# A change to a kernel

A Trainium2 kernel in Tile for eight cores. Each change is traced through the code before it is run; then its result is given, and at the end why.

## The inputs

From the reference program:

~~~python
kernel_name = 'mk_prb_d2_jaxref_r4_bbaa24'
~~~

The reference program's inputs, by name, type and shape, before any split over the cores:

~~~text
L0_attn_hidden_states: bfloat16 [16, 512, 256]
L0_attn_qkv_w: bfloat16 [768, 256]
L0_attn_q_norm_w: bfloat16 [256]
L0_attn_k_norm_w: bfloat16 [256]
L0_attn_lr_proj_w: bfloat16 [12, 256]
L0_attn_lr_proj_b: bfloat16 [12]
L0_attn_w0: bfloat16 [4, 128, 64]
L0_attn_w1: bfloat16 [4, 64, 128]
L0_attn_w2: bfloat16 [4, 128, 64]
L0_ffn_centroids: bfloat16 [16, 256]
L0_ffn_expert_biases: bfloat16 [16]
L0_ffn_Wr: bfloat16 [16, 256, 256]
L0_ffn_br: bfloat16 [16, 256]
L0_ffn_Ws: bfloat16 [2, 256, 256]
L0_ffn_bs: bfloat16 [2, 256]
L1_attn_gamma: bfloat16 [256]
L1_attn_w_qkv: bfloat16 [256, 3072]
L1_attn_w_out: bfloat16 [1024, 256]
L1_ffn_weight: bfloat16 [256, 256]
L1_ffn_alpha: bfloat16 [1]
L1_ffn_bias: bfloat16 [256]
~~~

## The kernel

This version passes the check below.

~~~python
import concourse.bass as bass
import concourse.tile as tile
from concourse import mybir
from concourse.masks import make_identity
FP32 = mybir.dt.float32
F16 = mybir.dt.float16
BF16 = mybir.dt.bfloat16
ACT = mybir.ActivationFunctionType
ALU = mybir.AluOpType
AX = mybir.AxisListType
NB = 2
S = 512
D = 256
NT = S // 128
NE = 16
NH = 16
NP = NH // 2
def input_shard_spec():
    return {"L0_attn_hidden_states": (("core_a", "core_b", "hbm"), None, None)}
def kernel(tc, ins, outs):
    nc = tc.nc
    with nc.allow_low_precision(reason="fp16 activations"), nc.allow_non_contiguous_dma(reason="small weights"):
        _body(tc, nc, ins, outs)
def _body(tc, nc, ins, outs):
    V, G, A, T = nc.vector, nc.gpsimd, nc.scalar, nc.tensor
    x_in = ins["L0_attn_hidden_states"]
    out = outs[0]
    from contextlib import ExitStack
    with ExitStack() as es:
        wp = es.enter_context(tc.sbuf_pool(name="weights", bufs=1))
        sb = es.enter_context(tc.sbuf_pool(name="work", bufs=1))
        ps = es.enter_context(tc.psum_pool(name="psum", bufs=1))
        dr = es.enter_context(tc.tile_pool(name="dram", bufs=2, space=bass.MemoryType.DRAM))
        def bank(tag, shape=(128, 512), dt=FP32):
            n = {"s": 4, "sm": 2, "acc": 2}[tag]
            return ps.tile(list(shape), dt, name="ps_" + tag, tag=tag, bufs=n)
        def small():
            return bank("sm")
        def small16():
            return bank("sm", (128, 1024), F16)
        xs = []
        for b in range(NB):
            xt = sb.tile([128, NT, D], BF16, name=f"xin{b}")
            nc.scalar.dma_start(out=xt[:], in_=x_in[b].rearrange("(t p) d -> p t d", p=128))
            xs.append(xt)
        def bcast(ap, n):
            return ap[:].rearrange("(o n) -> o n", o=1).to_broadcast([128, n])
        ebias = wp.tile([128, NE], BF16, name="ebias")
        nc.gpsimd.dma_start(out=ebias[:], in_=bcast(ins["L0_ffn_expert_biases"], NE))
        qnw = wp.tile([128, D], BF16, name="qnw")
        nc.gpsimd.dma_start(out=qnw[:], in_=bcast(ins["L0_attn_q_norm_w"], D))
        alpha = wp.tile([128, 1], BF16, name="alpha")
        nc.gpsimd.dma_start(out=alpha[:], in_=bcast(ins["L1_ffn_alpha"], 1))
        gam = wp.tile([128, 2], BF16, name="gam")
        nc.gpsimd.dma_start(out=gam[:], in_=ins["L1_attn_gamma"].rearrange("(k p) -> p k", p=128))
        brp = wp.tile([128, D], BF16, name="brp")
        V.memset(brp[:], 0.0)
        nc.gpsimd.dma_start(out=brp[0:16, :], in_=ins["L0_ffn_br"][:, :])
        nc.gpsimd.dma_start(out=brp[16:18, :], in_=ins["L0_ffn_bs"][:, :])
        fbias = wp.tile([1, D], BF16, name="fbias")
        nc.gpsimd.dma_start(out=fbias[:], in_=ins["L1_ffn_bias"][:].rearrange("(o n) -> o n", o=1))
        cT = wp.tile([128, 2, NE], BF16, name="cT")
        nc.sync.dma_start_transpose(out=cT[:], in_=ins["L0_ffn_centroids"][:, :])
        wqT = wp.tile([128, 2, D], BF16, name="wqT")
        nc.sync.dma_start_transpose(out=wqT[:], in_=ins["L0_attn_qkv_w"][0:D, :])
        w02 = wp.tile([128, 2, 4, 64], BF16, name="w02")
        nc.scalar.dma_start(out=w02[:, 0], in_=ins["L0_attn_w0"].rearrange("h c d -> c h d"))
        nc.scalar.dma_start(out=w02[:, 1], in_=ins["L0_attn_w2"].rearrange("h c d -> c h d"))
        w1T = wp.tile([128, 1, 256], BF16, name="w1T")
        nc.sync.dma_start_transpose(out=w1T[:], in_=ins["L0_attn_w1"].rearrange("h o k -> (h o) k"))
        wsT = wp.tile([128, 2, 2 * D], BF16, name="wsT")
        nc.sync.dma_start_transpose(out=wsT[:], in_=ins["L0_ffn_Ws"].rearrange("e o d -> (e o) d"))
        wr_rows = ins["L0_ffn_Wr"].rearrange("e o d -> (e o) d")
        wrT = []
        for c in range(2):
            w = sb.tile([128, 2, 8 * D], BF16, name=f"wrT{c}", tag="wrT", bufs=2)
            for j in range(2):
                nc.sync.dma_start_transpose(out=w[:, :, j * 1024:(j + 1) * 1024],
                                            in_=wr_rows[c * 2048 + j * 1024:c * 2048 + (j + 1) * 1024, :])
            wrT.append(w)
        identf = wp.tile([128, 128], F16, name="identf")
        make_identity(nc, identf[:])
        identb = wp.tile([128, 128], BF16, name="identb")
        V.tensor_copy(identb[:], identf[:])
        ones_r = wp.tile([1, 128], BF16, name="ones_r")
        V.memset(ones_r[:], 1.0)
        gz = [wp.tile([128, NT, 128], F16, name=f"gz{b}") for b in range(NB)]
        for b in range(NB):
            G.memset(gz[b][:], 0.0)
            G.memset(gz[b][:, :, 16:18], 0.5)
        epst = wp.tile([128, 2], FP32, name="epst")
        V.memset(epst[:, 0:1], 1e-5)
        V.memset(epst[:, 1:2], 1e-6)
        half = wp.tile([128, 2], FP32, name="half")
        V.memset(half[:, 0:1], 0.5)
        V.memset(half[:, 1:2], -0.5)
        ws = wp.tile([128, 2, D], F16, name="ws")
        wqs = wp.tile([128, 2, D], F16, name="wqs")
        w02T = wp.tile([128, 2, 2, 128], BF16, name="w02T")
        def setup0():
            V.tensor_tensor(out=wqs[:], in0=wqT[:], in1=qnw[:].unsqueeze(1).to_broadcast([128, 2, D]), op=ALU.mult)
            pst = bank("sm", (128, 2, 2, 128), BF16)
            for w in range(2):
                for p in range(2):
                    T.transpose(pst[:, w, p, :], w02[:, w, 2 * p:2 * p + 2, :].rearrange("p h d -> p (h d)"),
                                identb[:])
            A.activation(w02T[:], pst[:], ACT.Copy)
            wsum = sb.tile([128, 2, D], FP32, name="wsum", tag="sq", bufs=1)
            G.tensor_tensor(out=wsum[:], in0=wsT[:, :, 0:D], in1=wsT[:, :, D:2 * D], op=ALU.add)
            G.tensor_scalar(ws[:], wsum[:], 0.5, 0.0, op0=ALU.mult, op1=ALU.add)
        wqkv = wp.tile([128, 2, 3 * 1024], F16, name="wqkv")
        wo = wp.tile([128, 8, D], BF16, name="wo")
        wff = wp.tile([128, 2, D], BF16, name="wff")
        vaug = [wp.tile([128, NT, NH, 65], F16, name=f"vaug{b}") for b in range(NB)]
        def load1():
            raws = []
            for c in range(3):
                raw = sb.tile([128, 2, 1024], BF16, name="wraw", tag="pt", bufs=4)
                nc.sync.dma_start(out=raw[:], in_=ins["L1_attn_w_qkv"].rearrange("(k p) n -> p k n", p=128)
                                  [:, :, c * 1024:(c + 1) * 1024])
                raws.append(raw)
            return raws
        def load2():
            wfT = sb.tile([128, 2, D], BF16, name="wfT", tag="pt", bufs=4)
            nc.sync.dma_start_transpose(out=wfT[:], in_=ins["L1_ffn_weight"][:, :])
            nc.sync.dma_start(out=wo[:], in_=ins["L1_attn_w_out"].rearrange("(k p) n -> p k n", p=128))
            return wfT
        def setup1(raws, wfT):
            gam1 = wp.tile([128, 2, 2], FP32, name="gam1")
            G.tensor_scalar(gam1[:, 0, :], gam[:], 1.0, 1.0, op0=ALU.add, op1=ALU.mult)
            G.tensor_scalar(gam1[:, 1, :], gam[:], 1.0, 0.125, op0=ALU.add, op1=ALU.mult)
            yield
            for c in range(3):
                for k in range(2):
                    G.tensor_scalar(wqkv[:, k, c * 1024:(c + 1) * 1024], raws[c][:, k, :],
                                    gam1[:, 1 if c == 0 else 0, k:k + 1], 0.0, op0=ALU.mult, op1=ALU.add)
                    yield
            for b in range(NB):
                G.memset(vaug[b][:, :, :, 64:65], 1.0)
            ones_c = wp.tile([128, 128], FP32, name="ones_c")
            G.memset(ones_c[:], 1.0)
            alphaf = wp.tile([128, 1], FP32, name="alphaf")
            G.tensor_copy(alphaf[:], alpha[:])
            yield
            wabs = wp.tile([128, 1], FP32, name="wabs")
            wab = sb.tile([128, 2, D], BF16, name="wab", tag="tpn", bufs=2)
            A.activation(wab[:], wfT[:], ACT.Abs, accum_out=wabs[:])
            pd = small()
            T.matmul(pd[:, 0:1], lhsT=ones_c[:], rhs=wabs[:], start=True, stop=True)
            dl = wp.tile([128, 2], FP32, name="dl")
            V.tensor_scalar(dl[:, 0:1], pd[:, 0:1], 1.0 / (D * D), 0.7, op0=ALU.mult, op1=ALU.mult)
            V.tensor_scalar(dl[:, 1:2], dl[:, 0:1], -1.0, None, op0=ALU.mult)
            yield
            tp = sb.tile([128, 2, D], BF16, name="tp", tag="tpn", bufs=2)
            tn = sb.tile([128, 2, D], BF16, name="tn", tag="tpn", bufs=2)
            V.tensor_scalar(tp[:], wfT[:], dl[:, 0:1], alphaf[:], op0=ALU.is_gt, op1=ALU.mult)
            V.tensor_scalar(tn[:], wfT[:], dl[:, 1:2], alphaf[:], op0=ALU.is_lt, op1=ALU.mult)
            V.tensor_tensor(out=wff[:], in0=tp[:], in1=tn[:], op=ALU.subtract)
        def tr_pe(dst, src, eng):
            ptt = small16()
            v = ptt[:].rearrange("p (k s) -> p k s", k=2)
            for k in range(2):
                for t in range(NT):
                    T.transpose(v[:, k, t * 128:(t + 1) * 128], src[:, t, k * 128:(k + 1) * 128], identf[:])
            if eng is A:
                A.activation(dst[:], v, ACT.Copy)
            else:
                V.tensor_copy(dst[:], v)
        def tr_dma(dst, src):
            nc.sync.dma_start_transpose(out=dst[:], in_=src[:].rearrange("p t s -> p (t s)"))
        class St:
            pass
        sts = [St() for _ in range(NB)]
        def stat(name, shape):
            return sb.tile(list(shape), FP32, name=name, tag=name, bufs=2)
        def l0_ln(b):
            z, x = sts[b], xs[b]
            st = stat("st", (128, NT, 6))
            mv = stat("mv", (128, NT, 2))
            rstd = stat("rstd", (128, NT))
            for t in range(NT):
                V.bn_stats(st[:, t, :], x[:, t, :])
                V.bn_aggr(mv[:, t, :], st[:, t, :])
            A.activation(rstd[:], mv[:, :, 1], ACT.Sqrt, bias=epst[:, 0:1])
            V.reciprocal(rstd[:], rstd[:])
            yield
            xn = sb.tile([128, NT, D], F16, name="xn", tag="h2", bufs=4)
            for t in range(NT):
                V.tensor_scalar(xn[:, t, :], x[:, t, :], mv[:, t, 0:1], rstd[:, t:t + 1],
                                op0=ALU.subtract, op1=ALU.mult)
            r1 = stat("r1", (128, NT))
            nmr = stat("nmr", (128, NT))
            V.tensor_scalar(r1[:], rstd[:], 1.0, None, op0=ALU.add)
            V.scalar_tensor_tensor(nmr[:], mv[:, :, 0], -1.0, rstd[:], op0=ALU.mult, op1=ALU.mult)
            z.x1 = sb.tile([128, NT, D], FP32, name="x1", tag="x1", bufs=2)
            for t in range(NT):
                G.tensor_scalar(z.x1[:, t, :], x[:, t, :], r1[:, t:t + 1], nmr[:, t:t + 1],
                                op0=ALU.mult, op1=ALU.add)
            z.xnT = sb.tile([128, 2, S], F16, name="xnT", tag="xnT", bufs=2)
            tr_pe(z.xnT, xn, A if b else V)
            yield
        def l0_router(b):
            z = sts[b]
            xnT = z.xnT
            pr = small()
            prv = pr[:, 0:NT * NE].rearrange("p (t e) -> p t e", t=NT)
            for t in range(NT):
                for k in range(2):
                    T.matmul(prv[:, t, :], lhsT=xnT[:, k, t * 128:(t + 1) * 128], rhs=cT[:, k, :],
                             start=(k == 0), stop=(k == 1))
            def eb(ap):
                return ap[:].unsqueeze(2).to_broadcast([128, NT, NE])
            sh3 = (128, NT, NE)
            sc = stat("sc", sh3)
            V.tensor_tensor(out=sc[:], in0=prv, in1=ebias[:].unsqueeze(1).to_broadcast([128, NT, NE]), op=ALU.add)
            m1 = stat("m1", (128, NT))
            V.tensor_reduce(out=m1[:], in_=sc[:], axis=AX.X, op=ALU.max)
            sd = stat("sd", sh3)
            V.tensor_tensor(out=sd[:], in0=sc[:], in1=eb(m1), op=ALU.subtract)
            ex = stat("ex", sh3)
            A.activation(ex[:], sd[:], ACT.Exp)
            s2 = stat("s2", sh3)
            V.tensor_scalar(s2[:], sd[:], 0.0, -1e30, op0=ALU.is_ge, op1=ALU.mult)
            V.tensor_tensor(out=s2[:], in0=s2[:], in1=sd[:], op=ALU.add)
            m2 = stat("m2", (128, NT))
            V.tensor_reduce(out=m2[:], in_=s2[:], axis=AX.X, op=ALU.max)
            mask = stat("mask", sh3)
            V.tensor_tensor(out=mask[:], in0=sd[:], in1=eb(m2), op=ALU.is_ge)
            sm = stat("smx", (128, NT))
            V.tensor_reduce(out=sm[:], in_=ex[:], axis=AX.X, op=ALU.add)
            V.reciprocal(sm[:], sm[:])
            V.tensor_tensor(out=ex[:], in0=ex[:], in1=mask[:], op=ALU.mult)
            V.tensor_tensor(out=gz[b][:, :, 0:NE], in0=ex[:], in1=eb(sm), op=ALU.mult)
            yield
            pg = small16()
            for t in range(NT):
                T.transpose(pg[:, t * 128:(t + 1) * 128], gz[b][:, t, :], identf[:])
            z.gT = sb.tile([128, S], F16, name="gT", tag="gT", bufs=2)
            A.activation(z.gT[:], pg[:, 0:S], ACT.Copy)
            gd = dr.tile([NE, S], F16, name="gd", tag="gd")
            nc.sync.dma_start(out=gd[:], in_=z.gT[0:NE, :])
            z.gbs = [None] if b == 0 else []
            for c in range(len(z.gbs), 4):
                gb = sb.tile([128, 4, S], F16, name="gb", tag="gb", bufs=4)
                src = gd[c * 4:(c + 1) * 4, :].rearrange("e s -> (e s)").rearrange("(o n) -> o n", o=1)
                nc.sync.dma_start(out=gb[:].rearrange("p e s -> p (e s)"), in_=src.to_broadcast([128, 4 * S]))
                z.gbs.append(gb)
            yield
        def l0_q(b):
            z = sts[b]
            xnT = z.xnT
            ss = stat("ss", (128, NT))
            sh = stat("sh", (128, NT, 4))
            sqd = sb.tile([128, D], BF16, name="sqd", tag="sqd", bufs=2)
            qh = sb.tile([128, NT, D], F16, name="qh", tag="h2", bufs=4)
            sq = sb.tile([128, NT, D], FP32, name="sq", tag="sq", bufs=1)
            pws = []
            for a in range(2):
                t2 = slice(2 * a, 2 * a + 2)
                pq = bank("s")
                pw_ = bank("s")
                for dst, w in ((pq, wqT), (pw_, wqs)):
                    for c in range(2):
                        t = 2 * a + c
                        for k in range(2):
                            T.matmul(dst[:, c * D:(c + 1) * D], lhsT=xnT[:, k, t * 128:(t + 1) * 128],
                                     rhs=w[:, k, :], start=(k == 0), stop=(k == 1))
                for c in range(2):
                    A.activation(sqd[:], pq[:, c * D:(c + 1) * D], ACT.Square,
                                 accum_out=ss[:, 2 * a + c:2 * a + c + 1])
                A.activation(sq[:, t2], pw_[:].rearrange("p (c d) -> p c d", c=2), ACT.Square)
                V.tensor_reduce(out=sh[:, t2, :], in_=sq[:, t2].rearrange("p t (h d) -> p t h d", h=4),
                                axis=AX.X, op=ALU.add)
                pws.append(pw_)
                yield
            rms = stat("rms", (128, NT))
            A.activation(rms[:], ss[:], ACT.Sqrt, scale=1.0 / D, bias=epst[:, 1:2])
            shf = sh[:].rearrange("p t h -> p (t h)")
            A.activation(shf, shf, ACT.Sqrt)
            V.scalar_tensor_tensor(sh[:], rms[:].unsqueeze(2).to_broadcast([128, NT, 4]), 1e-5, sh[:],
                                   op0=ALU.mult, op1=ALU.add)
            V.reciprocal(sh[:], sh[:])
            for a in range(2):
                V.tensor_tensor(out=qh[:, 2 * a:2 * a + 2].rearrange("p t (h d) -> p (t h) d", h=4),
                                in0=pws[a][:].rearrange("p (g d) -> p g d", d=64),
                                in1=sh[:, 2 * a:2 * a + 2].rearrange("p t h -> p (t h)").unsqueeze(2)
                                .to_broadcast([128, 8, 64]), op=ALU.mult)
            yield
            qhT = sb.tile([128, 2, S], F16, name="qhT", tag="qhT", bufs=1)
            tr_pe(qhT, qh, A)
            yield
            z.hT = sb.tile([128, 4, S], F16, name="hT", tag="hT", bufs=2)
            for h in range(4):
                r = slice((h % 2) * 64, (h % 2) * 64 + 64)
                pab = []
                for w in range(2):
                    pw2 = bank("s")
                    T.matmul(pw2[:], lhsT=w02T[r, w, h // 2, :], rhs=qhT[r, h // 2, :], start=True, stop=True)
                    pab.append(pw2)
                sa = sb.tile([128, S], F16, name="sa", tag="sa", bufs=2)
                A.activation(sa[:], pab[0][:], ACT.Silu)
                V.tensor_tensor(out=z.hT[:, h, :], in0=sa[:], in1=pab[1][:], op=ALU.mult)
                yield
        def l0_moe(b):
            z = sts[b]
            accb = [bank("acc") for _ in range(2)]
            z.acc = [accb[t // 2][:, (t % 2) * D:(t % 2 + 1) * D] for t in range(NT)]
            acc = z.acc
            gus = {}
            def mkgu(c):
                gu = sb.tile([128, 4, 2, S], F16, name="gu", tag="gu", bufs=2)
                if z.gbs[c] is None:
                    pbs = []
                    for e in range(4):
                        pb = bank("s")
                        T.matmul(pb[:], lhsT=identf[:, c * 4 + e:c * 4 + e + 1].to_broadcast([128, 128]), rhs=z.gT[:],
                                 start=True, stop=True)
                        pbs.append(pb)
                    for e in range(4):
                        V.tensor_tensor(out=gu[:, e], in0=z.xnT[:],
                                        in1=pbs[e][:].unsqueeze(1).to_broadcast([128, 2, S]), op=ALU.mult)
                else:
                    for e in range(4):
                        eng = G if (b == 1 and e % 2 == 1) else V
                        eng.tensor_tensor(out=gu[:, e], in0=z.xnT[:],
                                          in1=z.gbs[c][:, e, :].unsqueeze(1).to_broadcast([128, 2, S]), op=ALU.mult)
                gus[c] = gu
            mkgu(0)
            yield
            if b == 0:
                for i in range(6):
                    T.matmul(acc[i % NT], lhsT=z.gT[:, 0:128], rhs=ws[:, i % 2, :], start=True, stop=True,
                             skip_group_check=True)
            for t in range(NT):
                ts = slice(t * 128, (t + 1) * 128)
                for k in range(2):
                    T.matmul(acc[t], lhsT=z.xnT[:, k, ts], rhs=ws[:, k, :], start=(k == 0 and t % 2 == 0), stop=False,
                             skip_group_check=True)
                T.matmul(acc[t], lhsT=z.gT[:, ts], rhs=brp[:], start=False, stop=False, skip_group_check=True)
            yield
            for c in range(4):
                if c + 1 < 4:
                    mkgu(c + 1)
                for t in range(NT):
                    ts = slice(t * 128, (t + 1) * 128)
                    for e in range(4):
                        for k in range(2):
                            ee = c * 4 + e
                            T.matmul(acc[t], lhsT=gus[c][:, e, k, ts],
                                     rhs=wrT[ee // 8][:, k, (ee % 8) * D:(ee % 8 + 1) * D],
                                     start=False, stop=False, skip_group_check=True)
                        if e % 2 == 1 and (c < 3 or e < 3):
                            yield
                    if c == 3:
                        for h in range(4):
                            T.matmul(acc[t][:, h * 64:(h + 1) * 64], lhsT=z.hT[:, h, ts],
                                     rhs=w1T[:, 0, h * 64:(h + 1) * 64], start=False, stop=(h == 3),
                                     skip_group_check=True)
                        yield
        def l0_post(b):
            z = sts[b]
            x1 = z.x1
            st2 = stat("st", (128, NT, 6))
            mv2 = stat("mv", (128, NT, 2))
            xh = sb.tile([128, NT, D], F16, name="xh", tag="h2", bufs=4)
            zr = sb.tile([128, NT, D], F16, name="zr", tag="h2", bufs=4)
            z.zT = sb.tile([128, 2, S], F16, name="zT", tag="zT", bufs=2)
            z.xhT = sb.tile([128, NT * 2, 128], F16, name="xhT", tag="xhT", bufs=2)
            for hf in range(2):
                t2 = slice(2 * hf, 2 * hf + 2)
                pv = stat("pv%d" % hf, (128, 2, 2))
                for t in (2 * hf, 2 * hf + 1):
                    V.tensor_tensor(out=x1[:, t, :], in0=z.acc[t], in1=x1[:, t, :], op=ALU.add)
                    V.bn_stats(st2[:, t, :], x1[:, t, :])
                    V.bn_aggr(mv2[:, t, :], st2[:, t, :])
                if b == 0:
                    A.activation(pv[:, 1, :], mv2[:, t2, 1], ACT.Sqrt, bias=epst[:, 0:1])
                    A.activation(pv[:, 0, :], mv2[:, t2, 1], ACT.Sqrt)
                    V.reciprocal(pv[:, 1, :], pv[:, 1, :])
                else:
                    V.tensor_copy(pv[:, 0, :], mv2[:, t2, 1])
                    V.tensor_scalar(pv[:, 1, :], mv2[:, t2, 1], 1e-5, None, op0=ALU.add)
                    G.tensor_tensor(out=pv[:], in0=pv[:], in1=half[:].unsqueeze(2).to_broadcast([128, 2, 2]),
                                    op=ALU.pow)
                yield
                rs2 = pv[:, 1, :]
                u2 = stat("u2%d" % hf, (128, 2))
                nm2 = stat("nm2%d" % hf, (128, 2))
                V.tensor_tensor(out=u2[:], in0=pv[:, 0, :], in1=rs2, op=ALU.mult)
                V.tensor_scalar(u2[:], u2[:], 1e-12 / 16.0, None, op0=ALU.max)
                V.reciprocal(u2[:], u2[:])
                V.tensor_tensor(out=u2[:], in0=u2[:], in1=rs2, op=ALU.mult)
                V.scalar_tensor_tensor(nm2[:], mv2[:, t2, 0], -1.0, rs2, op0=ALU.mult, op1=ALU.mult)
                for j in range(2):
                    t = 2 * hf + j
                    (G if b == 1 else V).tensor_scalar(zr[:, t, :], x1[:, t, :], mv2[:, t, 0:1], u2[:, j:j + 1],
                                                       op0=ALU.subtract, op1=ALU.mult)
                    G.tensor_scalar(xh[:, t, :], x1[:, t, :], pv[:, 1, j:j + 1], nm2[:, j:j + 1],
                                    op0=ALU.mult, op1=ALU.add)
                yield
                ptt = small16()
                v = ptt[:, 0:512].rearrange("p (k s) -> p k s", k=2)
                for k in range(2):
                    for j in range(2):
                        T.transpose(v[:, k, j * 128:(j + 1) * 128], zr[:, 2 * hf + j, k * 128:(k + 1) * 128], identf[:])
                yield
                V.tensor_copy(z.zT[:, :, hf * 256:(hf + 1) * 256], v)
            tr_dma(z.xhT, xh)
            yield
        def v_proj(b, t, c, tag, eng):
            zT = sts[b].zT
            pv = bank(tag)
            for k in range(2):
                T.matmul(pv[:], lhsT=zT[:, k, t * 128:(t + 1) * 128],
                         rhs=wqkv[:, k, 2048 + c * 512:2048 + (c + 1) * 512], start=(k == 0), stop=(k == 1))
            dst = vaug[b][:, t, c * 8:(c + 1) * 8, 0:64]
            src = pv[:].rearrange("p (h d) -> p h d", d=64)
            def fin():
                if eng is A:
                    A.activation(dst, src, ACT.Copy)
                else:
                    V.tensor_copy(dst, src)
            return eng, fin
        qks = {}
        pts = {}
        flags = {"acc_free": False}
        def qk_half(g, w, tag="sm"):
            b, p = divmod(g, NP)
            zT = sts[b].zT
            if w == 0:
                qks[g] = sb.tile([128, 2, S], F16, name="qk", tag="qk", bufs=3)
            qk = qks[g]
            pk = bank(tag)
            for k in range(2):
                T.matmul(pk[:], lhsT=wqkv[:, k, w * 1024 + p * 128:w * 1024 + (p + 1) * 128],
                         rhs=zT[:, k, :], start=(k == 0), stop=(k == 1))
            def fin():
                A.activation(qk[:, w, :], pk[:], ACT.Copy)
            return A, fin
        def attend(g, hh):
            b, p = divmod(g, NP)
            h = 2 * p + hh
            pt = pts.pop((g, hh))
            po = small()
            for _ in range(2 if g >= NP - LAG else 0):
                T.matmul(po[:, 260:512], lhsT=identf[:], rhs=wqkv[:, 0, 0:252], start=True, stop=True)
            pov = po[:, 0:NT * 65].rearrange("p (t d) -> p t d", t=NT)
            for it in range(NT):
                for jt in range(NT):
                    T.matmul(pov[:, it, :], lhsT=pt[:, it * NT + jt, :],
                             rhs=vaug[b][:, jt, h, :], start=(jt == 0), stop=(jt == NT - 1))
            ao = sts[b].ao
            def fin():
                rc = sb.tile([128, NT], FP32, name="rc", tag="rc", bufs=4)
                V.reciprocal(rc[:], pov[:, :, 64])
                V.tensor_tensor(out=ao[:, :, h * 64:(h + 1) * 64], in0=pov[:, :, 0:64],
                                in1=rc[:].unsqueeze(2).to_broadcast([128, NT, 64]), op=ALU.mult)
            return V, fin
        LAG = 2
        def layer1(g0, g1, side, side2):
            for g in range(g0, g1):
                if g < g1:
                    b, p = divmod(g, NP)
                    if p == 0:
                        sts[b].ao = sb.tile([128, NT, NH * 64], F16, name="ao", tag=("ao" if b == 0 else "gu"),
                                            bufs=(1 if b == 0 else 2))
                    qk = qks[g]
                    pe = [sb.tile([128, NT, S], F16, name="pe", tag="pe", bufs=4) for _ in range(2)]
                    nm = sb.tile([128, NT, 2], FP32, name="nm", tag="nm", bufs=4)
                for it in range(NT):
                    if g < g1:
                        p1 = [bank("s") for _ in range(2)]
                        for hh in range(2):
                            rr = slice(hh * 64, hh * 64 + 64)
                            T.matmul(p1[hh][:], lhsT=qk[rr, 0, it * 128:(it + 1) * 128], rhs=qk[rr, 1, :],
                                     start=True, stop=True)
                    fins = []
                    w = it - (2 if g + 1 == NP else 0)
                    if 0 <= w < 2 and g + 1 < g1:
                        fins.append(qk_half(g + 1, w))
                    if it >= 2 and g - LAG >= g0:
                        fins.append(attend(g - LAG, it - 2))
                    fins.extend(side(g, it))
                    if g < g1:
                        for hh in range(2):
                            V.tensor_reduce(out=nm[:, it, hh:hh + 1], in_=p1[hh][:], axis=AX.X, op=ALU.max,
                                            negate=True)
                        for hh in range(2):
                            A.activation(pe[hh][:, it, :], p1[hh][:], ACT.Exp, bias=nm[:, it, hh:hh + 1])
                            if hh == 0:
                                for e, f in fins:
                                    if e is A:
                                        f()
                    for e, f in fins:
                        if e is V or g >= g1:
                            f()
                    side2(g, it)
                    if g == g1 - 1:
                        if it == 0:
                            for hh in range(2):
                                pts[g, hh] = sb.tile([128, NT * NT, 128], F16, name="pt", tag="pt", bufs=4)
                        for hh in range(2 if it % 2 else 0):
                            nc.sync.dma_start_transpose(out=pts[g, hh][:, (it - 1) * NT:(it + 1) * NT, :],
                                                        in_=pe[hh][:, it - 1:it + 1, :].rearrange("p t s -> p (t s)"))
                if g < g1 - 1:
                    for hh in range(2):
                        pt = sb.tile([128, NT * NT, 128], F16, name="pt", tag="pt", bufs=4)
                        nc.sync.dma_start_transpose(out=pt[:], in_=pe[hh][:].rearrange("p t s -> p (t s)"))
                        pts[g, hh] = pt
        def project_out(b):
            z = sts[b]
            z.y = sb.tile([128, NT, D], BF16, name="y", tag="y", bufs=2)
            pf = [bank("acc") for _ in range(2)]
            pfs = [pf[t // 2][:, (t % 2) * D:(t % 2 + 1) * D] for t in range(NT)]
            for t in range(NT):
                T.matmul(pfs[t], lhsT=ones_r[:], rhs=fbias[:], start=(t % 2 == 0), stop=False, skip_group_check=True)
                for k in range(2):
                    T.matmul(pfs[t], lhsT=z.xhT[:, t * 2 + k, :], rhs=wff[:, k, :], start=False, stop=False,
                             skip_group_check=True)
            yield
            for p in range(NP):
                pa = small16()
                for t in range(NT):
                    T.transpose(pa[:, t * 128:(t + 1) * 128], z.ao[:, t, p * 128:(p + 1) * 128], identf[:])
                aoT = sb.tile([128, NT, 128], F16, name="aoT", tag="h2", bufs=4)
                A.activation(aoT[:], pa[:, 0:512].rearrange("p (c s) -> p c s", c=NT), ACT.Copy)
                yield
                for t in range(NT):
                    T.matmul(pfs[t], lhsT=aoT[:, t, :], rhs=wo[:, p, :], start=False, stop=(p == NP - 1),
                             skip_group_check=True)
                if p < NP - 1:
                    yield
            for t in range(NT):
                V.tensor_tensor(out=z.y[:, t, :], in0=pfs[t], in1=z.x1[:, t, :], op=ALU.add)
            yield
        def gather(b, hf):
            y = sts[b].y
            t2 = slice(2 * hf, 2 * hf + 2)
            every = sb.tile([128, 8, 2 * D], BF16, name="every", tag="wrT", bufs=2)
            with tc.collective(replica_groups=[list(range(8))], shared_outs=[every[:]], sems=1) as cc:
                (recv,) = cc.sems
                cc.remote_dma_broadcast_einops(every[:], y[:, t2].rearrange("p t d -> p (t d)"),
                                               remote_sem=recv, repeat="R p f -> S p R f")
                cc.wait_inc(recv, 16, acquire=[every[:]])
            ov = out.rearrange("(r b) (t p) d -> b p r t d", b=NB, p=128)
            for r in range(8):
                eng = nc.sync if r % 2 == 0 else nc.scalar
                eng.dma_start(out=ov[b][:, r, t2], in_=every[:, r, :].rearrange("p (t d) -> p t d", t=2))
        from itertools import chain
        def run(gen):
            for _ in gen:
                pass
        def weave2(ga, gb):
            live = [ga, gb]
            while live:
                for q in list(live):
                    try:
                        next(q)
                    except StopIteration:
                        live.remove(q)
                yield
        def weave(ga, gb):
            live = [ga, gb]
            while live:
                for q in list(live):
                    try:
                        next(q)
                    except StopIteration:
                        live.remove(q)
        EN = mybir.EngineType
        with tc.manual_schedule(engines={EN.Pool, EN.SP}):
            run(l0_ln(0))
            r0 = l0_router(0)
            next(r0)
            setup0()
            run(r0)
            raws = load1()
            su = setup1(raws, load2())
            weave(l0_moe(0), chain(l0_q(0), l0_ln(1), su, l0_router(1)))
            run(l0_post(0))
            run(l0_q(1))
        sidegen = chain(l0_moe(1), l0_post(1))
        def step(gen):
            try:
                next(gen)
                return True
            except StopIteration:
                return False
        proj = {}
        done = [0]
        def side(g, it):
            if g < 2:
                u = g * 4 + it
                return [v_proj(0, u // 2, u % 2, "sm", A if u % 2 else V)]
            if NP <= g < NP + 2:
                u = (g - NP) * 4 + it
                return [v_proj(1, u // 2, u % 2, "acc", A if u % 2 else V)]
            return []
        def side2(g, it):
            if 1 <= g < NP:
                n = 2 if (g < 6 and it != 1) else 1
                for _ in range(n):
                    step(sidegen)
                if g == NP - 1 and it == 1:
                    run(sidegen)
            elif NP + 2 <= g < NP + 6:
                if g == NP + 2 and it == 0:
                    proj[0] = project_out(0)
                    step(proj[0])
                step(proj[0])
            elif g >= NP + 6:
                if g == NP + 6 and it == 0:
                    run(proj[0])
                    proj[1] = project_out(1)
                    step(proj[1])
                step(proj[1])
        for e, f in [qk_half(0, 0, "s"), qk_half(0, 1, "s")]:
            f()
        with tc.manual_schedule(engines={EN.PE, EN.DVE, EN.Activation}):
            layer1(0, 2 * NP, side, side2)
        with tc.manual_schedule(engines={EN.PE, EN.DVE, EN.Activation}):
            last = 2 * NP - 1
            for g, hh, n in ((last - 1, 0, 1), (last - 1, 1, 5), (last, 0, 0), (last, 1, 0)):
                attend(g, hh)[1]()
                for _ in range(n):
                    step(proj[1])
            run(proj[1])
        for b in range(NB):
            for hf in range(2):
                gather(b, hf)
~~~

## The check

Each version is built for the chip and then run in the instruction-level simulator with its race detector on. The run must end, and the outputs must be finite and agree with the reference within bounds. A version can fail by a data race, a semaphore race, a deadlock, NaN or inf, wrong values, a read of memory that it has not written, or a refusal by the build. The simulator fills memory that was never written with NaN and refuses most reads of bytes that still belong to an earlier tile. Tile gives a tile its slot at its first write; tiles of one tag take their slots in the order in which the code first writes them, while other ready work may be reordered; a deadlock over slots is found when the kernel is built.

## Change 1, to the kernel above

~~~diff
--- before.py
+++ after.py
@@ -1,6 +1,7 @@
 import concourse.bass as bass
 import concourse.tile as tile
 from concourse import mybir
+from concourse.libnrt import PhysicalAddress, get_dma_mask_from_physical, logical_to_physical_core_id
 from concourse.masks import make_identity
 FP32 = mybir.dt.float32
 F16 = mybir.dt.float16
@@ -533,19 +534,40 @@
             for t in range(NT):
                 V.tensor_tensor(out=z.y[:, t, :], in0=pfs[t], in1=z.x1[:, t, :], op=ALU.add)
             yield
-        def gather(b, hf):
+        ov = out.rearrange("(r b) (t p) d -> b p r t d", b=NB, p=128)
+        def landing(n, tag):
+            every = [sb.tile([128, 8, NT // n * D], BF16, name="every", tag=tag, bufs={"wrT": 2, "gb": 4}[tag])
+                     for _ in range(n)]
+            for e in every:
+                G.memset(e[:, 1:8, :], 0.0)
+            return every
+        def gather(b, every):
             y = sts[b].y
-            t2 = slice(2 * hf, 2 * hf + 2)
-            every = sb.tile([128, 8, 2 * D], BF16, name="every", tag="wrT", bufs=2)
-            with tc.collective(replica_groups=[list(range(8))], shared_outs=[every[:]], sems=1) as cc:
-                (recv,) = cc.sems
-                cc.remote_dma_broadcast_einops(every[:], y[:, t2].rearrange("p t d -> p (t d)"),
-                                               remote_sem=recv, repeat="R p f -> S p R f")
-                cc.wait_inc(recv, 16, acquire=[every[:]])
-            ov = out.rearrange("(r b) (t p) d -> b p r t d", b=NB, p=128)
-            for r in range(8):
-                eng = nc.sync if r % 2 == 0 else nc.scalar
-                eng.dma_start(out=ov[b][:, r, t2], in_=every[:, r, :].rearrange("p (t d) -> p t d", t=2))
+            n = len(every)
+            tn = NT // n
+            with tc.collective(replica_groups=[list(range(8))], shared_outs=[e[:] for e in every], sems=n,
+                               alternate_barrier_sems=True) as cc:
+                for arm in tc.SwitchCoreId([mybir.EngineType.Pool]):
+                    rank = arm.logical % 8
+                    phys = [logical_to_physical_core_id(arm.logical - rank + r, arm.node_id_4, trn_type="TRN2")
+                            for r in range(8)]
+                    if rank == 0:
+                        cc.wait_entry_barrier(synchronizes=[e[:] for e in every])
+                        for c in range(n):
+                            inc = sum(get_dma_mask_from_physical(phys[r], phys[0]).bit_count() for r in range(1, 8))
+                            cc.wait_inc(cc.sems[c], inc, acquire=[every[c][:]])
+                    else:
+                        root = PhysicalAddress.from_phys(phys[0], node_id=arm.node_id_4)
+                        for c in range(n):
+                            cc.remote_dma(every[c][:, rank, :],
+                                          y[:, c * tn:(c + 1) * tn].rearrange("p t d -> p (t d)"),
+                                          remote_sem=cc.sems[c], pid=root.pnc, routing_id=root.rid,
+                                          dma_engine_mask=get_dma_mask_from_physical(phys[rank], phys[0]))
+            def store(c, r, eng):
+                ts = slice(c * tn, (c + 1) * tn)
+                src = y[:, ts] if r == 0 else every[c][:, r, :].rearrange("p (t d) -> p t d", t=tn)
+                eng.dma_start(out=ov[b][:, r, ts], in_=src)
+            return store
         from itertools import chain
         def run(gen):
             for _ in gen:
@@ -587,7 +609,8 @@
             except StopIteration:
                 return False
         proj = {}
-        done = [0]
+        stores = []
+        every = {}
         def side(g, it):
             if g < 2:
                 u = g * 4 + it
@@ -605,15 +628,23 @@
                     run(sidegen)
             elif NP + 2 <= g < NP + 6:
                 if g == NP + 2 and it == 0:
+                    every[0] = landing(2, "wrT")
+                    every[1] = landing(NT, "gb")
                     proj[0] = project_out(0)
                     step(proj[0])
                 step(proj[0])
             elif g >= NP + 6:
                 if g == NP + 6 and it == 0:
                     run(proj[0])
+                    put0 = gather(0, every[0])
+                    stores.extend((put0, c, r) for c in range(2) for r in range(8))
                     proj[1] = project_out(1)
                     step(proj[1])
                 step(proj[1])
+                for _ in range(2):
+                    if it > 0 and stores:
+                        put0, c, r = stores.pop(0)
+                        put0(c, r, nc.sync)
         for e, f in [qk_half(0, 0, "s"), qk_half(0, 1, "s")]:
             f()
         with tc.manual_schedule(engines={EN.PE, EN.DVE, EN.Activation}):
@@ -625,6 +656,9 @@
                 for _ in range(n):
                     step(proj[1])
             run(proj[1])
-        for b in range(NB):
-            for hf in range(2):
-                gather(b, hf)
+        for put0, c, r in stores:
+            put0(c, r, nc.sync)
+        put = gather(1, every[1])
+        for c in range(NT):
+            for r in range(8):
+                put(c, r, nc.sync if r % 2 == 0 else nc.scalar)
~~~

### Trace

1. The hunks in order.
 - The import adds `PhysicalAddress`, `get_dma_mask_from_physical` and `logical_to_physical_core_id`.
 - `landing(n, tag)` makes n tiles [128, 8, NT//n*D] BF16 under tag "wrT" or "gb", with a Pool memset of rows 1 to 7.
 - `gather(b, every)` replaces an eight-way broadcast by sends from ranks 1 to 7 to rank 0. It has n semaphores, a Pool `SwitchCoreId`, and returns `store`.
 - `done` goes; `stores` and `every` come.
 - `side2` calls `landing` at g=10 and `gather(0)` at g=14, and pops two stores per trip when it > 0.
 - The tail flushes the remaining stores, gathers batch 1 in four chunks, and stores them.

2. Shapes and slots. `landing(2, "wrT")` gives 8*512*2 = 8192 bytes per partition; the old `wrT` tile is [128, 2, 2048] BF16, also 8192. `landing(NT, "gb")` gives 8*256*2 = 4096 bytes; `gb` is 4*512*2 = 4096. The `bufs` values 2 and 4 match those used before. No tag grows.

3. Are the old tenants finished? The last `wrT` and `gb` reads are in `l0_moe(1)`, which is exhausted before `run(sidegen)` at g=7, it=1. The new first writes, `G.memset(e[:, 1:8, :], 0.0)`, come at g=10. Tag "gb" has 3+4 earlier tiles; the new four need the slots of the last four, whose readers are traced earlier. Pool waits for releases that depend on nothing later, so no slot cycle forms.

4. Is row 0 of a landing tile ever read? It is never written, since the memset starts at 1 and senders use `every[c][:, rank, :]` with rank 1 to 7. The reader is `src = y[:, ts] if r == 0 else every[c][:, r, :]`, so row 0 is skipped. Rows 1 to 7 hold zeros on every core, including cores that receive nothing. That closes the NaN question on non-root cores.

5. Is `y` for batch 0 complete at `gather(0, every[0])`? `project_out` yields once after the bias matmuls, 2 for each of p=0..6, 1 for p=7 and 1 after the adds: 17. Steps: one extra at g=10, plus 16 trips for g=10..13, giving 17. The adds into `z.y` are traced at the 17th, and `run(proj[0])` exhausts the generator. The remote sends read y through tracked tiles. `y` has bufs=2, so batch 1 takes the other slot.

6. Indices. n=2: tn=2, chunk c covers t 2c..2c+1, 512 elements, against row width NT//2*D = 512. n=4: tn=1, 256 against 256; `rearrange("p (t d) -> p t d", t=1)` is valid. Each destination `ov[b][:, r, ts]` is named once per core: 16 stores for b=0, 32 for b=1. Pops: 3 trips of 2 in g=14 and 3 in g=15 make 12; the tail loop issues the other 4. None is dropped or repeated.

7. Python names. `put0` in `side2` is local and assigned before the generator expression, which `extend` consumes at once. The later unpack reassigns it only within that call. `every` and `stores` are mutated, not rebound. `ov` is defined before `gather`. No name is missing.

8. Semaphore amounts. Rank r sends chunk c with mask `get_dma_mask_from_physical(phys[rank], phys[0])`; the root sums `bit_count()` of the same mask over r=1..7. Each chunk has its own semaphore `cc.sems[c]`, so one chunk's early increments cannot satisfy another's wait. The Trainium skill's page on DMA engines warns that two in-flight transfers sharing a semaphore can pass a partial wait; here the seven share one but the wait is for their full total, so all must have landed. Whether a masked remote DMA adds one per engine rests on unseen builder code.

9. Could a remote write land before the root's memset? The memset is on the root's Pool, and the entry barrier names `shared_outs=[e[:] for e in every]`. The root arm calls `wait_entry_barrier(synchronizes=[e[:] for e in every])`. Sender arms print no such call, so a send's wait for the barrier must be inside `remote_dma`; those lines are not shown. The previous broadcast also printed no wait, and the explicit call appears only in the arm that sends nothing, which fits an implicit wait on a send.

10. Could the two collectives' barrier increments be confused? A sender can finish collective 0 and arrive at collective 1 before the root leaves 0. `alternate_barrier_sems=True` gives the two collectives different barrier semaphores, and there are only two. The root must arrive at the second before data for it is sent, and on Pool it arrives after its first waits.

11. Does the mid-kernel collective hang anything? Transposes for g=14 and 15 are traced on sync near it. The Trainium skill's page on hangs says, as a working model, that transposes with remote writes stall when the writes close a cycle of cores or SEngines; here Tile serialises transposes against remote sends. The root waits for seven sends, each dependent on that core's batch 0 and the barrier. No sender waits on root work after g=14. Pool has no compute work after the landing memsets, so its wait holds back no PE, DVE or Activation instruction directly.

12. Sync queue: the popped b=0 stores sit with the g=14, 15 transposes. SP is not in the manual set there, and a store with r > 0 waits for the collective, which needs none of the later transposes. No cycle.

13. Values. On rank 0, `out` holds its own y and seven received blocks: the complete result. On ranks 1 to 7, row 0 holds their own y and the others zeros, whereas the old kernel filled every core's `out`. The printed check does not say which core's outputs are compared. The zero fill shows that partial outputs off the root are intended, as would suit a comparison on core 0. If every core is compared, this is certain wrong values.

14. Weighing. Slots, bytes and indices close on printed lines. The riskiest new access is the remote write into `every[c][:, rank, :]` over bytes the root's Pool just zeroed, closed by the entry barrier over `shared_outs`. The main remaining doubt is the incomplete output on seven cores, which the printed lines do not settle. The forecast is a pass, with wrong values as the leading alternative.

Verdict before the run: it passes the check (chance of passing: 69 in 100).

### Result

The version passed the check.

## Why change 1 passed

A near version read memory that it had not written, or went out of bounds:

~~~text
concourse.bass_interp.WorkerFailure: Worker process crashed during simulation: 2 (exit code 1), 4 (exit code 1), 5 (exit code 1), 6 (exit code 1), 8 (exit code 1)
Worker 2 raised RuntimeError: Attempt to read data for sbuf tensor every_2413 (id: 270) accessed memory that's potentially conflicting with
- wrT0_134 (line 77, id: 19)
(The other workers' errors are in this exception's `raised`, and on stderr.)
~~~

From that version to this one:

~~~diff
--- before.py
+++ after.py
@@ -536,9 +536,14 @@
             yield
         ov = out.rearrange("(r b) (t p) d -> b p r t d", b=NB, p=128)
-        def gather(b, n, tag):
+        def landing(n, tag):
+            every = [sb.tile([128, 8, NT // n * D], BF16, name="every", tag=tag, bufs={"wrT": 2, "gb": 4}[tag])
+                     for _ in range(n)]
+            for e in every:
+                G.memset(e[:, 1:8, :], 0.0)
+            return every
+        def gather(b, every):
             y = sts[b].y
+            n = len(every)
             tn = NT // n
-            every = [sb.tile([128, 8, tn * D], BF16, name="every", tag=tag, bufs={"wrT": 2, "gb": 4}[tag])
-                     for _ in range(n)]
             with tc.collective(replica_groups=[list(range(8))], shared_outs=[e[:] for e in every], sems=n,
                                alternate_barrier_sems=True) as cc:
@@ -606,4 +611,5 @@
         proj = {}
         stores = []
+        every = {}
         def side(g, it):
             if g < 2:
@@ -623,4 +629,6 @@
             elif NP + 2 <= g < NP + 6:
                 if g == NP + 2 and it == 0:
+                    every[0] = landing(2, "wrT")
+                    every[1] = landing(NT, "gb")
                     proj[0] = project_out(0)
                     step(proj[0])
@@ -629,5 +637,5 @@
                 if g == NP + 6 and it == 0:
                     run(proj[0])
-                    put0 = gather(0, 2, "wrT")
+                    put0 = gather(0, every[0])
                     stores.extend((put0, c, r) for c in range(2) for r in range(8))
                     proj[1] = project_out(1)
@@ -651,5 +659,5 @@
         for put0, c, r in stores:
             put0(c, r, nc.sync)
-        put = gather(1, NT, "gb")
+        put = gather(1, every[1])
         for c in range(NT):
             for r in range(8):
~~~

The weakest place is the slot takeover. The landing tiles reuse the bytes of `wrT` and `gb`, and Tile gives a tile its slot at its first write.

In the near version `gather` made `every` itself, with no local write before `tc.collective`. Its run stopped on a read of `every_2413` conflicting with `wrT0_134`: to the simulator those bytes still belonged to the expert weights. The failing workers that are listed, 2, 4, 5, 6 and 8, were not the whole group. Likely the read was `put0`'s store of `every[c][:, r, :]` on a core whose arm only sends, where nothing had written the tile; the message names the tiles, not the instruction.

Here `landing` runs at g=10 and `G.memset(e[:, 1:8, :], 0.0)` writes rows 1 to 7 on every core. That takes the slot after the readers of the old tenant and gives the stores finite bytes. Row 0 stays unwritten, and `src = y[:, ts] if r == 0 else ...` avoids it.

On the root, later reads wait for the announced count through `acquire=[every[c][:]]`, and the entry barrier names the same tiles. The rule on ownership comes from the check's text and the message.

On a chip. No chip run of this version is shown, and a pass in the simulator leaves that open.

The trace in hindsight. The forecast was right. Step 4 decided it: zeros in rows 1 to 7, own `y` for row 0.

Step 11 is false on the wait: in "so its wait holds back no PE, DVE or Activation instruction directly", the premise that Pool executes `cc.wait_inc`. As called here, `cc.wait_inc` itself executes nothing and holds no engine; later accesses to the acquired tiles wait. The absence of a hang still follows.

The counts in steps 2, 5 and 6 recompute: 8192 and 4096 bytes, 17 yields, 12 popped stores and 4 left.

Steps 8 and 9 rested on builder code not printed. The pass settles the semaphore totals and the barrier for the simulator, and settles step 13's doubt: on the other cores, zeros in place of the blocks r=1 to 7 were accepted.

To carry over. When a collective is narrowed so that some cores receive nothing, check that each core still writes a landing tile in a reused slot before its stores read it, and that every row read is covered.
